# A change to a kernel

A Trainium2 kernel in raw Bass. Each change is traced through the code before it is run; then its result is given, and at the end why.

## The inputs

From the reference program:

~~~python
kernel_name = 'mk_audio_tower_d2_tok_audfeat1024_r4_a8d014'
~~~

The reference program's inputs, by name, type and shape:

~~~text
x: float32 [64, 32, 125]
L0_tok_W: float32 [256, 512]
L0_attn_W_qkv: float32 [256, 4096]
L0_attn_W_out: float32 [2048, 256]
L0_ffn_router_w: float32 [256, 8]
L0_ffn_w1: float32 [8, 256, 704]
L0_ffn_v1: float32 [8, 256, 704]
L0_ffn_w2: float32 [8, 704, 256]
L0_ffn_bias: float32 [256]
L1_attn_w_attn: float32 [256, 768]
L1_attn_b_attn: float32 [768]
L1_attn_la_attn: float32 [256, 16]
L1_attn_lb_attn: float32 [16, 768]
L1_attn_w_proj: float32 [256, 256]
L1_attn_b_proj: float32 [256]
L1_attn_la_proj: float32 [256, 16]
L1_attn_lb_proj: float32 [16, 256]
L1_attn_kv_scale: float32 []
L1_attn_kv_zero_point: float32 []
L1_ffn_W1: float32 [1024, 256]
L1_ffn_b1: float32 [1024]
L1_ffn_W2: float32 [256, 1024]
L1_ffn_b2: float32 [256]
~~~

## The kernel

This version passes the check below. Parts that the changes do not touch are left out, as marked.

~~~python
from contextlib import ExitStack
import concourse.bass as bass
from concourse import mybir
F32 = mybir.dt.float32
BF16 = mybir.dt.bfloat16
I32 = mybir.dt.int32
U32 = mybir.dt.uint32
ALU = mybir.AluOpType
ACT = mybir.ActivationFunctionType
AX = mybir.AxisListType
RMAX = bass.bass_isa.ReduceOp.max
P = 128
B, S, D = 64, 15, 256
T = B * S
NC = 2
TC = T // NC
GRP = 4 * S
NG = T // GRP
GC = NG // NC
GP = 64
NT = T // 120
DK = D // P
# ... lines 23 to 26 left out
WE_COLS = DK * 2 * F + 6 * D
# ... lines 28 to 39 left out
FH = F // 2
# ... lines 41 to 44 left out
def build(nc, a, out):
    ctx = ExitStack()
    with ctx:
        def sb(name, shape, dt=F32):
            return ctx.enter_context(nc.sbuf_tensor(name, shape, dt))
        def sem(name):
            return ctx.enter_context(nc.semaphore(name))
        ps = ctx.enter_context(nc.psum_tensor("ps", [P, 8, 512], F32))
        h = sb("h", [P, DK, T])
        hn_flat = sb("hn", [P, DK * NG * GP])
        hn = hn_flat[:, :].rearrange("p (k g t) -> p k g t", k=DK, g=NG)
# ... lines 56 to 65 left out
            return arena[:, n0:n0 + n]
        QT_AT, KT_AT, PT_AT, V_AT, OT_AT, S_AT = 0, 2048, 2880, 3840, 5888, 7808
        MASK_AT, WQKV_AT, WOUT_AT = 9856, 10816, 11840
        xp = cut(0, 3840).rearrange("p (c k t) -> p c k t", c=NC, k=KT_TOK)
        w_tok = cut(S_AT, 1024).rearrange("p (k d) -> p k d", k=KT_TOK)
# ... lines 71 to 76 stand in the diff
        vB = cut(V_AT, 1024).rearrange("p (g d) -> p g d", g=NG)
        oT = cut(OT_AT, 1920).rearrange("p (r t) -> p r t", r=2)
        sc = cut(S_AT, 2048).rearrange("p (c g r k) -> p c g r k", c=NC, g=GC, r=2)
        mask0 = cut(MASK_AT, 960).rearrange("p (n r k) -> p n r k", n=NPAIR, r=2)
        w_qkv = cut(WQKV_AT, 1024).rearrange("p (k n) -> p k n", k=DK)
        w_out = cut(WOUT_AT, 512).rearrange("p (r n) -> p r n", r=2)
        w_out_last = cut(WQKV_AT, 512).rearrange("p (r n) -> p r n", r=2)
        stat0 = sb("stat0", [P, NC, 3, GC * 2])
        hs = nc.dram_tensor("hs", (T, D), F32, kind="Internal").ap()
        ys = nc.dram_tensor("ys", (TOPK * T + NSLOT * P, D), F32, kind="Internal").ap()
# ... lines 87 to 94 left out
        down_b = hn_flat[:, 0:6 * D]
# ... lines 96 to 126 left out
        zeros = sb("zeros", [P, D])
# ... lines 128 to 138 left out
        before = route_const[:, 0:TT]
# ... lines 140 to 154 left out
        kv_scale, kv_zero, quarter, mask1 = small1[:, 16:17], small1[:, 17:18], small1[:, 18:22], small1[:, 22:37]
# ... lines 156 to 165 left out
        v1B_flat = lay(15744, 4096)
# ... lines 167 to 170 left out
        blocks1 = [part.rearrange("p (i m) -> p i m", i=16) for part in blocks1_parts]
        blocks1_rows = [part.rearrange("p (n k) -> p n k", k=GP) for part in blocks1_parts]
        oT1 = cut(512, 1920).rearrange("p (f t) -> p f t", f=DK)
        w_up = lay(28160, 2048)
        w_down = lay(30208, 2048)
# ... lines 176 to 178 left out
        q_stat = lay(34496, 64)
# ... lines 180 to 182 left out
        mask1_b = cut(3336, 8).bitcast(BF16)[:, 0:S]
# ... lines 184 to 195 left out
        ln_mean, ln_xc_set, ln_sq_set = sem("ln_mean"), sem("ln_xc_set"), sem("ln_sq_set")
        ln_var, ln_sd_set, ln_rs_set, hn_set = sem("ln_var"), sem("ln_sd_set"), sem("ln_rs_set"), sem("hn_set")
        ln_spread = sem("ln_spread")
        qk_done, qk_copied, v_done = sem("qk_done"), sem("qk_copied"), sem("v_done")
        v_copied = [sem("v_copied0"), sem("v_copied1")]
        s_done, s_masked, s_max, s_less = sem("s_done"), sem("s_masked"), sem("s_max"), sem("s_less")
# ... lines 202 to 208 stand in the diff
        places_set, hot_set = sem("places_set"), sem("hot_set")
        before_set, gate_hot_set, gates_turned, gates_set = (
            sem("before_set"), sem("gate_hot_set"), sem("gates_turned"), sem("gates_set"))
        turned_to_slots, rows_in_set, rows_out_set, experts_set = (
            sem("turned_to_slots"), sem("rows_in_set"), sem("rows_out_set"), sem("experts_set"))
# ... lines 214 to 220 left out
        att1_in, small1_in, bv_in, ffn1_in = sem("att1_in"), sem("small1_in"), sem("bv_in"), sem("ffn1_in")
        lora_done, lora_added, lay_zeroed = sem("lora_done"), sem("lora_added"), sem("lay_zeroed")
        late_zeroed = sem("late_zeroed")
        zeros_set, ys_zeroed, token_in, last_hot_set = (
            sem("zeros_set"), sem("ys_zeroed"), sem("token_in"), sem("last_hot_set"))
        y_left = sem("y_left")
# ... lines 227 to 232 stand in the diff
        inv_set = sem("inv_set")
        s1_done, s1_max, s1_less = sem("s1_done"), sem("s1_max"), sem("s1_less")
        prob1_low, k1_half = sem("prob1_low"), sem("k1_half")
        exp1_done, sum1_done, rec1_done, prob1_set = sem("exp1_done"), sem("sum1_done"), sem("rec1_done"), sem("prob1_set")
        t1_done, pt1_copied, pv1_done, ot1_copied = sem("t1_done"), sem("pt1_copied"), sem("pv1_done"), sem("ot1_copied")
        out1_done, h_att1 = sem("out1_done"), sem("h_att1")
        w_max, w_all, w_step, w_rounded, w_q_set = sem("w_max"), sem("w_all"), sem("w_step"), sem("w_rounded"), sem("w_q_set")
# ... lines 240 to 254 left out
        def bank(b, n=TC):
            return ps[:, b, 0:n]
        def mean_bank(l, c):
            return 0 if l == 3 and c == 0 else 4 + c
        def spread_bank(l, c):
            return 1 if l == 3 and c == 0 else 6 + c
        def ln_pe(pe, l, c, wait_h):
            wait_h(pe, c)
            for k in range(DK):
                mm = pe.matmul(bank(mean_bank(l, c)), mean_w[:, :], h[:, k, c * TC:(c + 1) * TC],
                               start=(k == 0), stop=(k == DK - 1))
            mm.then_inc(ln_mean, 1)
        def ln_pe_var(pe, l, c):
            pe.wait_ge(ln_sq_set, 2 * l + c + 1)
            for t in range(4):
                for k in range(DK):
                    mm = pe.matmul(ps[0:TT, spread_bank(l, c), t:t + 1], ln_sq[:, c, k, t * TT:(t + 1) * TT], mean_w[:, 0:1],
                                   start=(k == 0), stop=(k == DK - 1))
            mm.then_inc(ln_var, 1)
        def keep_warm(pe, n, b=7):
            for _ in range(n):
                pe.matmul(bank(b, P), mean_w[:, :], mean_w[:, :], start=True, stop=True)
        def ln_pe_spread(pe, l, c):
            if l == 0 and c == 0:
                pe.wait_ge(ident_in, 16)
            pe.wait_ge(ln_rs_set, 2 * l + c + 1)
            for t in range(4):
                mm = pe.matmul(ps[:, spread_bank(l, c), t * TT:(t + 1) * TT], rstd[:, c, t:t + 1].broadcast_to([TT, P]),
                               ident[0:TT, 0:TT], start=True, stop=True)
            mm.then_inc(ln_spread, 1)
        def ln_dve_center(dve, l, c, wait_h):
            wait_h(dve, c)
            dve.wait_ge(ln_mean, 2 * l + c + 1)
            dve.tensor_tensor(ln_xc[:, c, :, :], h[:, :, c * TC:(c + 1) * TC],
                              bank(mean_bank(l, c)).unsqueeze(1).broadcast_to([P, DK, TC]), ALU.subtract).then_inc(ln_xc_set, 1)
        def ln_dve_invert(dve, l, c):
            dve.wait_ge(ln_sd_set, 2 * l + c + 1)
            dve.reciprocal(rstd[:, c, :], rstd[:, c, :]).then_inc(ln_rs_set, 1)
        def ln_dve_scale(dve, l, c):
            dve.wait_ge(ln_spread, 2 * l + c + 1)
            if l == 0 and c == 0:
                dve.wait_ge(hn_zeroed, 1)
            for k in range(DK):
                norm_out = (hn_dense[:, k, c * TC:(c + 1) * TC].rearrange("p (g t) -> p g t", g=GC) if l % 2
                            else hn[:, k, c * GC:(c + 1) * GC, 0:GRP])
                i = dve.tensor_tensor(norm_out,
                                      ln_xc[:, c, k, :].rearrange("p (g t) -> p g t", g=GC),
                                      bank(6 + c).rearrange("p (g t) -> p g t", g=GC), ALU.mult)
            i.then_inc(hn_set, 1)
        def ln_act_square(act, l, c):
            act.wait_ge(ln_xc_set, 2 * l + c + 1)
            act.activation(ln_sq[:, c, :, :], ln_xc[:, c, :, :], ACT.Square).then_inc(ln_sq_set, 1)
        def ln_act_sqrt(act, l, c):
            act.wait_ge(ln_var, 2 * l + c + 1)
            act.activation(rstd[:, c, :], ps[0:TT, spread_bank(l, c), 0:4], ACT.Sqrt, bias=eps[0:TT, 0:1]).then_inc(ln_sd_set, 1)
# ... lines 310 to 315 left out
        def h_after_moe(eng, c):
# ... lines 317 to 320 left out
        def load_table(act, function):
            n = next(tables)
            act.activation(probe[:, n:n + 1], eps[0:1, :], function)
        block = ctx.enter_context(nc.Block())
        @block.sync
        def _(sp):
# ... lines 327 to 340 left out
            sp.dma_start(ys[0:TOPK * T, :].rearrange("(t p) d -> p t d", p=TT),
                         zeros[0:TT, :].unsqueeze(1).broadcast_to([TT, TOPK * NT, D])).then_inc(ys_zeroed, 16)
# ... lines 343 to 358 left out
            for c in range(NC):
                sp.wait_ge(rows_copied, 2 * (c + 1))
                sp.dma_start(hs[c * TC:(c + 1) * TC, :].rearrange("(t p) d -> p t d", p=TT),
# ... lines 362 to 376 left out
            for c in range(NC):
                for n in range(TOPK):
                    r0 = n * T + c * TC
                    sp.dma_start(y_got[0:TT, n, 4 * c:4 * c + 4, :],
                                 ys[r0:r0 + TC, :].rearrange("(t p) d -> p t d", p=TT)).then_inc(got[c], 16)
            sp.wait_ge(down_done, NSLOT)
            sp.dma_start(b_v, a["b_v"]).then_inc(bv_in, 16)
            sp.dma_start(w_up, a["w_up"]).then_inc(ffn1_in, 16)
            sp.dma_start(w_down, a["w_down"]).then_inc(ffn1_in, 16)
            for c in range(NC):
                for m in range(DK):
                    sp.wait_ge(final[c], m + 1)
                    sp.dma_start(out[:, m, c * TC:(c + 1) * TC], out_sb[:, m, c * TC:(c + 1) * TC]).then_inc(out_done, 16)
            sp.wait_ge(out_done, 16 * NC * DK)
        @block.tensor
        def _(pe):
            pe.wait_ge(ones_set, 3)
            keep_warm(pe, 12)
            for c in range(NC):
                if c == 1:
                    pe.wait_ge(x_late_in, 16)
                for k in range(KT_TOK):
                    if c == 0 and k % 2 == 0:
                        pe.wait_ge(tok_in[k // 2], 32)
                    for m in range(DK):
                        mm = pe.matmul(bank(2 * c + m), w_tok[:, k, m * P:(m + 1) * P], xp[:, c, k, :],
# ... lines 403 to 405 left out
            for c in range(NC):
                ln_pe(pe, 0, c, h_after_tok)
            keep_warm(pe, 4, 0)
            for c in range(NC):
                ln_pe_var(pe, 0, c)
                keep_warm(pe, 4, 0)
                ln_pe_spread(pe, 0, c)
            def project_qk(i, c, first, banks):
                if c == 0:
                    pe.wait_ge(wqkv_in, 16 * i + 16)
                for n in range(3):
# ... lines 417 to 422 left out
                    for k in range(DK):
                        mm = pe.matmul(bank(banks[n]), w_qkv[:, k, col:col + P],
                                       hn[:, k, c * GC:(c + 1) * GC, 0:GRP], start=(k == 0), stop=(k == DK - 1))
                    mm.then_inc(qk_done, 1)
            def scores(i, c, first):
                pe.wait_ge(qk_copied, 6 * i + 3 * c + 3)
                if first and c == 0:
# ... lines 430 to 436 stand in the diff
                            mm = pe.matmul(ps[GP * hq:GP * (hq + 1), 2 + r, g * GRP:(g + 1) * GRP],
                                           qT[HD0 * r:HD0 * (r + 1), c * GC + g, hq, :],
                                           kT[HD0 * r:HD0 * (r + 1), g * GRP:(g + 1) * GRP], start=True, stop=True)
                        if g == GC - 1:
                            mm.then_inc(s_done, 1)
            def values(i):
                for vb in range(2):
                    pe.wait_ge(qk_copied, 6 * i + 2 + vb)
                    for t in range(4):
                        for k in range(DK):
                            mm = pe.matmul(ps[:, 1 - vb, t * P:(t + 1) * P],
                                           hn[:, k, 8 * vb + 2 * t:8 * vb + 2 * t + 2, :],
# ... lines 449 to 459 left out
            def weigh_values(i, n, c, first=False):
# ... lines 461 to 463 left out
                for g in range(GC):
                    if g % 4 == 0:
                        pe.wait_ge(pt_copied, 2 * n + g // 4 + 1)
                        pe.sem_inc(pv_begun, 1)
                    for r in range(2):
                        for hq in range(2):
                            mm = pe.matmul(ps[64 * hq:64 * hq + 64, 6 + r, g * GRP:(g + 1) * GRP],
                                           vB[64 * r:64 * r + 64, c * GC + g, :],
                                           pT[64 * r:64 * r + 64, g, hq * GRP:(hq + 1) * GRP], start=True, stop=True)
                        if g == GC - 1:
                            mm.then_inc(pv_done, 1)
            def project_out(i, n, c, last=False):
                banks = 2 * c if last else 4
# ... lines 477 to 479 left out
                for m in range(DK):
# ... lines 481 to 487 left out
                    for k in range(2):
                        mm = pe.matmul(bank(banks + m), (w_out_last if last else w_out)[:, k, m * P:(m + 1) * P],
                                       oT[:, k, c * TC:(c + 1) * TC], start=(k == 0), stop=(k == 1))
                    mm.then_inc(wo_done, 1)
            def pair(i, first=False):
                if first:
                    pe.wait_ge(hn_set, 1)
# ... lines 495 to 501 left out
                else:
                    pe.wait_ge(hn_set, 2)
# ... lines 504 to 516 left out
            ln_pe(pe, 1, 0, h_after_att0)
# ... lines 518 to 522 left out
            def route_logits(c):
                pe.wait_ge(hn_set, 2 + c + 1)
# ... lines 525 to 529 left out
            def turn_normed(c):
                pe.wait_ge(hn_set, 2 + c + 1)
# ... lines 532 to 567 left out
            to_slots(slice(0, 2), ps[:, 6, 0:2 * NSLOT]).then_inc(turned_to_slots, 1)
            pe.wait_ge(lora_in, 16)
            pe.wait_ge(rows_copied, 2 * NC)
            def low_rank(i, b_at, a_at=0, at=0, n=512):
                part = slice(32 * i, 32 * i + 32)
# ... lines 573 to 582 left out
            to_slots(slice(2, 5), ps[:, 5, 0:3 * NSLOT]).then_inc(gates_turned, 1)
# ... lines 584 to 589 left out
            def up(t, b, e, banks, both=True):
                if both:
                    pe.wait_ge(up_staged, 2 * t + banks[0] // 2 + 1)
# ... lines 593 to 614 left out
            def down(t, b, first=False, both=True):
# ... lines 616 to 624 left out
                for f in range(6):
                    mm = pe.matmul(ps[0:HALF, 6, 0:D], hid_T[:, b, f, 0:HALF],
                                   experts[:, e, W2_AT + f * D:W2_AT + (f + 1) * D], start=(f == 0), stop=(f == 5))
                    if both:
                        mm = pe.matmul(ps[HALF:P, 6, 0:D], hid_T[:, b, f, HALF:P], down_b[:, f * D:(f + 1) * D],
# ... lines 630 to 655 left out
            def add_last(c, n, w):
                rows = HALF if n else P
                pe.wait_ge(y_split, 3 * n + w + 1)
                for m in range(DK):
                    mm = pe.matmul(bank(2 * c + m), y_parts[n][0:rows, w, m * P:(m + 1) * P],
                                   last_hot[0:rows, n, c * TC:(c + 1) * TC], start=(n == 0 and w == 0),
# ... lines 662 to 675 left out
            add_last(0, 0, 0)
            add_last(1, 0, 0)
            down(NSLOT - 1, 0, both=False)
            add_rows(0)
            add_tail(0)
# ... lines 681 to 708 stand in the diff
                                       start=(k == 0), stop=(k == DK - 1))
                    if t % 2:
                        mm.then_inc(v1_done, 1)
            def scores1(u):
                c = u // 2
                if u == 0:
                    pe.wait_ge(lay_zeroed, 5)
                    pe.wait_ge(mask1_set, 1)
# ... lines 717 to 720 left out
                pe.matmul(bank(u).rearrange("p (n k) -> p n k", k=S), ident_b[:, :],
                          mask1_b.unsqueeze(1).broadcast_to([P, 2 * NH1, S]), start=True, stop=False,
                          skip_group_check=True)
                for g in range(4):
                    for f in range(DK):
                        for i in range(4):
                            seq = (4 * u + g) * 4 + i
                            at = (g * DK + f) * GRP
                            mm = pe.matmul(ps[32 * i:32 * i + 32, u, at:at + GRP].rearrange("p (j k) -> p j k", j=4),
# ... lines 730 to 752 left out
            def weigh_values1(u):
# ... lines 754 to 761 left out
                for f in range(DK):
                    for g in range(4):
                        for j in range(4):
                            at = (4 * f + g) * GRP
                            mm = pe.matmul(ps[32 * j:32 * j + 32, 6 + u % 2, at:at + GRP].rearrange("p (s q) -> p s q", s=4),
# ... lines 767 to 770 left out
            def project_out1(c):
                pe.wait_ge(ot1_copied, 2 * c + 2)
                pe.wait_ge(s1_less, 2 * c + 2)
                if c == 0:
                    pe.wait_ge(v1_biased, 4)
                for m in range(DK):
                    for k in range(DK):
# ... lines 778 to 790 stand in the diff
            values1(1)
            turn_probs1(0)
            turn_probs1(1)
            weigh_values1(0)
            weigh_values1(1)
# ... lines 796 to 799 left out
            ln_pe(pe, 3, 0, h_after_att1)
            weigh_values1(3)
            keep_warm(pe, 3, 4)
            project_out1(1)
            keep_warm(pe, 4, 4)
            ln_pe(pe, 3, 1, h_after_att1)
            ln_pe_var(pe, 3, 0)
            keep_warm(pe, 2, 4)
            ln_pe_var(pe, 3, 1)
            ln_pe_spread(pe, 3, 0)
            keep_warm(pe, 2, 4)
            ln_pe_spread(pe, 3, 1)
            pe.wait_ge(w_q_set, 1)
            keep_warm(pe, 5, 4)
            pe.wait_ge(x_range, 1)
            keep_warm(pe, 4, 4)
            pe.wait_ge(x_all, 1)
            keep_warm(pe, 7, 4)
            for m in range(HM):
                for c in range(NC):
# ... lines 820 to 823 left out
                    for k in range(DK):
                        mm = pe.matmul(bank(2 * (m % 4) + c), w_up_q[:, k, m * P:(m + 1) * P],
                                       x_q[:, k, c * TC:(c + 1) * TC], start=(k == 0), stop=(k == DK - 1))
                mm.then_inc(up1_done, 1)
            pe.wait_ge(hid1_set, HM)
            for n in range(2, 5):
                pe.wait_ge(hid_range, 2 * n)
                keep_warm(pe, 16, 0)
            pe.wait_ge(hid_range, 10)
            keep_warm(pe, 2, 0)
            pe.wait_ge(hid_all, 1)
            pe.wait_ge(w_q_set, 2)
            keep_warm(pe, 13, 0)
            for c in range(NC):
                for k in range(0, HM, 2):
                    pe.wait_ge(hid_q_set, c * HM // 2 + k // 2 + 1)
                    for m in range(DK):
                        for k2 in (k, k + 1):
                            mm = pe.matmul(bank(2 * c + m), w_down_q[:, k2, m * P:(m + 1) * P],
                                           hid_q[:, k2, c * TC:(c + 1) * TC], start=(k2 == 0), stop=(k2 == HM - 1))
# ... lines 844 to 846 left out
        def _(act):
            act.wait_ge(ones_set, 3)
            load_table(act, ACT.Sqrt)
            for c in range(NC):
                ln_act_square(act, 0, c)
            for c in range(NC):
                ln_act_sqrt(act, 0, c)
            load_table(act, ACT.Exp)
            def copy_qk(i, c, first, banks):
                for n in range(3):
                    act.wait_ge(qk_done, 6 * i + 3 * c + n + 1)
                    if n == 0:
                        if not (first and c == 0):
                            act.wait_ge(s_done, 4 * i + 2 * c)
                        act.activation(kT, bank(banks[n]), ACT.Copy).then_inc(qk_copied, 1)
                    else:
                        act.activation(qT[:, c * GC:(c + 1) * GC, n - 1, 0:GRP],
                                       bank(banks[n]).rearrange("p (g q) -> p g q", g=GC), ACT.Copy,
                                       scale=HD0 ** -0.5).then_inc(qk_copied, 1)
            def copy_probs(n, first=False):
                for b in range(2):
# ... lines 868 to 870 left out
                    act.activation(pT[:, 4 * b:4 * b + 4, :].rearrange("p g (h q) -> p g h q", h=2),
                                   ps[:, 4 + b, :].rearrange("p (g h q) -> p g h q", g=4, h=2)[:, :, :, 0:GRP],
                                   ACT.Copy).then_inc(pt_copied, 1)
            def exps(i, c):
                act.wait_ge(s_less, 2 * i + c + 1)
                act.activation(sc[:, c, :, :, 0:GRP], sc[:, c, :, :, 0:GRP], ACT.Exp).then_inc(exp_done, 1)
            def copy_values(i, first):
# ... lines 878 to 880 left out
                for half in range(2):
                    for r in range(2):
                        ins = act.activation(
                            vB[64 * r:64 * r + 64, half:8:2, :],
                            ps[64 * half:64 * half + 64, 1, 0:512].rearrange("p (t r d) -> p t r d", t=4, r=2)[:, :, r, :],
                            ACT.Copy)
                ins.then_inc(v_copied[0], 1)
            def copy_out(n, c):
                for r in range(2):
                    act.wait_ge(pv_done, 2 * n + r + 1)
                    act.activation(oT[:, r, c * TC:(c + 1) * TC], bank(6 + r), ACT.Copy).then_inc(ot_copied, 1)
# ... lines 892 to 910 left out
            load_table(act, ACT.Sqrt)
            copy_out(2 * NPAIR - 1, 1)
            def copy_rows(c):
                for n in range(2 * c, 2 * c + 2):
                    act.wait_ge(rows_turned, n + 1)
                    act.activation(hn_rows[0:TT, 2 * n:2 * n + 2, :], ps[0:TT, n, :], ACT.Copy).then_inc(rows_copied, 1)
            ln_act_square(act, 1, 0)
            ln_act_sqrt(act, 1, 0)
            ln_act_square(act, 1, 1)
            ln_act_sqrt(act, 1, 1)
            load_table(act, ACT.Exp)
            copy_rows(0)
            act.wait_ge(route_step, LOGITS_LESS)
            act.activation(prob, prob, ACT.Exp).then_inc(route_exp, 1)
            load_table(act, ACT.Gelu)
            copy_rows(1)
            def copy_x(t, b):
                act.wait_ge(x_turned, t + 1)
                act.activation(x_T[:, b, :, :], bank(7, D), ACT.Copy).then_inc(x_copied, 1)
            def stage_down(t, at=2):
# ... lines 931 to 933 left out
                act.activation(down_b, experts[:, e, W2_AT:W2_AT + 6 * D], ACT.Copy).then_inc(down_staged, 1)
            def expert_tile(t, b, at=2):
                for j in range(2):
                    act.wait_ge(up_done, 4 * t + j + 1)
                    act.activation(hid[:, b, j * FH:(j + 1) * FH], bank(j, FH), ACT.Gelu).then_inc(gelu_done, 1)
# ... lines 939 to 943 left out
            def copy_hidden(t, b):
                act.wait_ge(hid_turned, 2 * t + 1)
                act.activation(hid_T[:, b, 0:4, :], ps[:, 4, :], ACT.Copy).then_inc(hidT_a, 1)
            act.wait_ge(lora_done, 1)
            act.wait_ge(rows_stored, 16 * NC)
            for i in range(4):
                act.activation(deltas[i], ps[:, i, :], ACT.Copy, scale=LORA_SCALE).then_inc(lora_copied, 1)
# ... lines 951 to 954 left out
            expert_tile(1, 1, at=1)
            with act.Fori(1, NSLOT // 2) as u:
                expert_tile(2 * u, 0)
                expert_tile(2 * u + 1, 1)
# ... lines 959 to 979 stand in the diff
                    for r in range(2):
                        ins = act.activation(q1_sets[:, i, 32 * c:32 * c + 32, r, 0:S], src, ACT.Identity,
                                             bias=b_q[:, i, r:r + 1], scale=q_scale[:, r:r + 1])
                    ins.then_inc(qk1_copied, 1)
            def part_keys1(c):
                act.wait_ge(k1_step, 2 * c + 2)
                act.activation(k1[:, 3, :, c * TC:(c + 1) * TC], kq[:, c, :, :], ACT.Copy,
                               scale=quarter[:, 3:4]).then_inc(k1_set, 1)
            def copy_values1(c):
                act.wait_ge(v1_step, 2 * c + 2)
                act.wait_ge(v_zeroed, 4)
                for half in range(2):
                    for r in range(2):
                        i = act.activation(
                            v1B[64 * r:64 * r + 64, GC * c + half:GC * (c + 1):2, :, HD1 * r:HD1 * (r + 1)],
# ... lines 995 to 998 left out
            def exps1(u):
                act.wait_ge(s1_less, u + 1)
                act.activation(sc1[:, u, :, :], sc1[:, u, :, :], ACT.Exp).then_inc(exp1_done, 1)
            def copy_probs1(u):
                for n in range(4) if u < 2 else (0, 2):
                    act.wait_ge(t1_done, 4 * u + n + 1)
                    if u > 1 and n == 0:
                        act.wait_ge(pv1_done, u - 1)
                    act.activation(pT1_banks[:, u % 2, n, :], ps[:, turn_bank(u, n), :], ACT.Copy).then_inc(pt1_copied, 1)
            def copy_out1(u):
                act.wait_ge(pv1_done, u + 1)
# ... lines 1010 to 1020 stand in the diff
            part_keys1(1)
            copy_q1(1)
            copy_values1(0)
            exps1(2)
            exps1(3)
            load_table(act, ACT.Sqrt)
# ... lines 1027 to 1036 left out
            def finish_weights(w, wide_w, wide_q):
                act.wait_ge(w_rounded, w + 1)
                act.activation(wide_q.rearrange("p k n -> p (k n)"), wide_w, ACT.Copy, bias=-MAGIC).then_inc(w_q_set, 1)
            finish_weights(0, w_up, w_up_q)
            ln_act_square(act, 3, 1)
            ln_act_sqrt(act, 3, 0)
            ln_act_sqrt(act, 3, 1)
            load_table(act, ACT.Gelu)
            finish_weights(1, w_down, w_down_q)
            load_table(act, ACT.Gelu)
            act.wait_ge(x_inv, 1)
            for c in range(NC):
                act.activation(x_m[:, :, c * TC:(c + 1) * TC], hn_dense[:, :, c * TC:(c + 1) * TC], ACT.Copy,
                               bias=MAGIC, scale=q_stat[:, 28:29]).then_inc(x_rounded, 1)
            for m in range(HM):
                act.wait_ge(up1_done, m + 1)
                act.activation(hid1[:, m, :].rearrange("p (c t) -> p c t", c=NC),
                               ps[:, 2 * (m % 4):2 * (m % 4) + 2, 0:TC], ACT.Gelu, bias=b_up[:, m:m + 1],
                               scale=q_stat[:, 20:21]).then_inc(hid1_set, 1)
            act.wait_ge(hid_inv, 1)
            for n in range(HM):
                c, m = n // 4, n % 4 * 2
                part = hid1[:, m:m + 2, c * TC:(c + 1) * TC]
                act.activation(part, part, ACT.Copy, bias=MAGIC, scale=q_stat[:, 52:53]).then_inc(hid_rounded, 1)
            for m in range(DK):
# ... lines 1062 to 1064 left out
                act.activation(out_sb[:, m, 0:TC], bank(m), ACT.Copy, scale=q_stat[:, 21:22]).then_inc(out_scaled, 1)
        @block.vector
        def _(dve):
            dve.memset(mean_w[:, :], 1.0 / D).then_inc(ones_set, 1)
            dve.memset(eps[:, :], EPS).then_inc(ones_set, 1)
            dve.memset(hn[:, :, :, GRP:GP], 0.0).then_inc(hn_zeroed, 1)
            dve.wait_ge(pe_in, 16)
            for c in range(NC):
                for m in range(DK):
                    dve.wait_ge(tok_done, 2 * c + m + 1)
                    dve.tensor_tensor(h[:, m, c * TC:(c + 1) * TC].rearrange("p (b s) -> p b s", s=S),
                                      bank(2 * c + m).rearrange("p (b s) -> p b s", s=S),
                                      pe_sb[:, m, :].unsqueeze(1).broadcast_to([P, TC // S, S]),
                                      ALU.add).then_inc(h_added, 1)
            for c in range(NC):
                ln_dve_center(dve, 0, c, h_after_tok)
            for c in range(NC):
                ln_dve_invert(dve, 0, c)
                ln_dve_scale(dve, 0, c)
            def rows(c):
                return sc[:, c, :, :, 0:GRP].rearrange("p g r k -> p (g r) k")
            def stat(c, n):
                return stat0[:, c, n, :].unsqueeze(2).broadcast_to([P, 2 * GC, GRP])
            def mask_and_max(i, c, first):
# ... lines 1089 to 1094 left out
                for r in range(2):
                    dve.wait_ge(s_done, 2 * n + r + 1)
                    dve.tensor_tensor(
                        sc[:, c, :, r, 0:GRP], bank(2 + r).rearrange("p (g k) -> p g k", g=GC),
                        mask0[:, i, r, :].unsqueeze(1).broadcast_to([P, GC, GRP]), ALU.add).then_inc(s_masked, 1)
                dve.wait_ge(s_masked, 2 * n + 2)
                dve.tensor_reduce(stat0[:, c, 0, :], rows(c), AX.X, ALU.max).then_inc(s_max, 1)
                dve.wait_ge(s_max, n + 1)
                dve.tensor_tensor(rows(c), rows(c), stat(c, 0), ALU.subtract).then_inc(s_less, 1)
            def sums(i, c):
                n = 2 * i + c
                dve.wait_ge(exp_done, n + 1)
                dve.tensor_reduce(stat0[:, c, 1, :], rows(c), AX.X, ALU.add).then_inc(sum_done, 1)
# ... lines 1108 to 1119 left out
            def add_out(i, c, last=False):
                n = 2 * i + c
                for m in range(DK):
                    dve.wait_ge(wo_done, 2 * n + m + 1)
                    part = h[:, m, c * TC:(c + 1) * TC]
                    dve.tensor_tensor(part, bank(2 * c + m if last else 4 + m), part, ALU.add).then_inc(h_added, 1)
# ... lines 1126 to 1198 left out
            dve.scalar_tensor_tensor(slot_row, slot_tile, -float(P), slots_f, ALU.mult, ALU.add).then_inc(places_set, 1)
# ... lines 1200 to 1227 left out
            def add_moe(c):
                dve.wait_ge(y_turned, c + 1)
                for m in range(DK):
                    part = h[:, m, c * TC:(c + 1) * TC]
                    dve.scalar_tensor_tensor(part, bank(2 * c + m), moe_bias[:, m:m + 1], part,
                                             ALU.add, ALU.add).then_inc(h_moe, 1)
            def gate_values(t, b):
                for j in range(2):
                    dve.wait_ge(gelu_done, 2 * t + j + 1)
                    dve.wait_ge(up_done, 4 * t + j + 3)
                    part = hid[:, b, j * FH:(j + 1) * FH]
                    dve.tensor_tensor(part, bank(2 + j, FH), part, ALU.mult).then_inc(hid_set, 1)
# ... lines 1240 to 1249 left out
            def stage_up(t, part, e, first=False):
                if not first:
                    dve.wait_ge(up_done, 4 * t - 2 + 2 * part)
                dve.tensor_copy(up_b[:, :, part * F:(part + 1) * F],
                                experts[:, e, 0:DK * 2 * F].rearrange("p (k n) -> p k n", k=DK)
                                [:, :, part * F:(part + 1) * F]).then_inc(up_staged, 1)
# ... lines 1256 to 1273 left out
            for part in range(2):
                stage_up(0, part, e, first=True)
# ... lines 1276 to 1323 left out
            ln_dve_center(dve, 2, 0, h_after_moe)
# ... lines 1325 to 1327 left out
            dve.memset(hn[:, :, :, GRP:GP], 0.0)
            dve.reciprocal(inv_scale, kv_scale).then_inc(inv_set, 1)
            dve.tensor_scalar(q_scale, half, kv_scale, HD1 ** -0.5, ALU.mult, ALU.mult).then_inc(inv_set, 1)
            dve.tensor_scalar(minus_zero, kv_zero, -1.0, None, ALU.mult).then_inc(inv_set, 1)
            add_moe(1)
            dve.wait_ge(inv_set, 3)
# ... lines 1334 to 1349 stand in the diff
                dve.tensor_scalar(part, part, 255.0, MAGIC, ALU.min, ALU.add).then_inc(k1_step, 1)
                dve.wait_ge(k1_step, 2 * c + 1)
                dve.tensor_scalar(part, part, MAGIC, kv_zero, ALU.subtract, ALU.subtract).then_inc(k1_step, 1)
                dve.wait_ge(k1_step, 2 * c + 2)
                for j in range(3):
                    ins = dve.tensor_scalar(k1[:, j, :, c * TC:(c + 1) * TC], part, quarter[:, j:j + 1], None, ALU.mult)
                ins.then_inc(k1_half, 1)
            def bias_values1(c):
                for n in range(2 * c, 2 * c + 2):
                    dve.wait_ge(v1_done, n + 1)
                    dve.scalar_tensor_tensor(v1[:, 2 * n:2 * n + 2, :],
                                             ps[:, value_bank(n), :].rearrange("p (t n) -> p t n", t=2), inv_scale,
                                             b_v_levels.unsqueeze(1).broadcast_to([P, 2, D]),
                                             ALU.mult, ALU.add).then_inc(v1_biased, 1)
            def values1(c):
                part = v1[:, 4 * c:4 * c + 4, :]
                dve.wait_ge(v1_biased, 2 * c + 2)
                dve.tensor_scalar(part, part, 0.0, MAGIC, ALU.max, ALU.add).then_inc(v1_step, 1)
                dve.wait_ge(v1_step, 2 * c + 1)
                dve.tensor_scalar(part, part, MAGIC + 255.0, MAGIC, ALU.min, ALU.subtract).then_inc(v1_step, 1)
            def stats1(u, n):
                return stat1[:, u, n, :].unsqueeze(2).broadcast_to([P, 2 * NH1, S])
            def less_max1(u):
                rows = sc1[:, u, :, :]
                dve.wait_ge(s1_done, u + 1)
                scored = bank(u).rearrange("p (n k) -> p n k", k=S)
                dve.tensor_reduce(stat1[:, u, 0, :], scored, AX.X, ALU.max).then_inc(s1_max, 1)
                dve.wait_ge(s1_max, u + 1)
                dve.tensor_tensor(rows, scored, stats1(u, 0), ALU.subtract).then_inc(s1_less, 1)
            def sums1(u):
                dve.wait_ge(exp1_done, u + 1)
                dve.tensor_reduce(stat1[:, u, 1, :], sc1[:, u, :, :], AX.X, ALU.add).then_inc(sum1_done, 1)
                dve.wait_ge(sum1_done, u + 1)
                dve.reciprocal(stat1[:, u, 2, :], stat1[:, u, 1, :]).then_inc(rec1_done, 1)
            def place_probs1(u):
                dve.wait_ge(t1_done, 4 * u - 4)
                dve.wait_ge(rec1_done, u + 1)
                for i in range(place_split(u)):
                    rows = slice(32 * i, 32 * i + 32)
                    ins = dve.tensor_tensor(blocks1_rows[u % 2][rows, :, S * i:S * i + S], sc1[rows, u, :, :],
                                            stats1(u, 2)[rows], ALU.mult)
# ... lines 1391 to 1399 stand in the diff
            keys1(1)
            sums1(0)
            sums1(1)
            bias_values1(0)
            values1(0)
# ... lines 1405 to 1409 left out
            values1(1)
            sums1(3)
            place_probs1(3)
            def scale_weights(w, wide_w):
                dve.tensor_scalar(wide_w, wide_w, q_stat[:, 6 + w:7 + w], MAGIC, ALU.mult, ALU.add).then_inc(w_step, 1)
            def clip_weights(w, wide_w):
                dve.wait_ge(w_step, 3 + w)
                dve.tensor_scalar(wide_w, wide_w, MAGIC - 127.0, MAGIC + 127.0, ALU.max, ALU.min).then_inc(w_rounded, 1)
# ... lines 1418 to 1422 left out
            def add_out1(c):
                for m in range(DK):
                    dve.wait_ge(out1_done, 2 * c + m + 1)
                    part = h[:, m, c * TC:(c + 1) * TC]
                    dve.scalar_tensor_tensor(part, bank(2 * c + m), b_proj[:, m:m + 1], part, ALU.add, ALU.add)\
                        .then_inc(h_att1, 1)
            def scale_range(c):
                dve.wait_ge(ln_spread, 6 + c + 1)
                dve.tensor_tensor_reduce(hn_dense[:, :, c * TC:(c + 1) * TC], ln_xc[:, c, :, :],
                                         bank(spread_bank(3, c)).unsqueeze(1).broadcast_to([P, DK, TC]),
                                         1.0, -3e38, ALU.mult, ALU.max,
                                         accum_out=q_stat[:, 12 + c:13 + c]).then_inc(hn_set, 1)
            def range_low(c):
                dve.wait_ge(hn_set, 6 + c + 1)
                dve.tensor_reduce(q_stat[:, 14 + c:15 + c], hn_dense[:, :, c * TC:(c + 1) * TC], AX.XY, ALU.min,
# ... lines 1438 to 1441 left out
            ln_dve_center(dve, 3, 0, h_after_att1)
            dve.wait_ge(w_all, 1)
            dve.tensor_scalar(q_stat[:, 4:6], q_stat[:, 2:4], 1.0 / 127.0, 1e-8, ALU.mult, ALU.max).then_inc(w_step, 1)
            dve.wait_ge(w_step, 1)
            dve.reciprocal(q_stat[:, 6:8], q_stat[:, 4:6]).then_inc(w_step, 1)
            dve.wait_ge(w_step, 2)
            scale_weights(0, w_up)
            clip_weights(0, w_up)
            add_out1(1)
            scale_weights(1, w_down)
            ln_dve_center(dve, 3, 1, h_after_att1)
            ln_dve_invert(dve, 3, 0)
            clip_weights(1, w_down)
            scale_range(0)
            ln_dve_invert(dve, 3, 1)
# ... lines 1457 to 1459 left out
            def levels(at, all_reduced, step_sem, inv_sem, factor, w):
                dve.wait_ge(all_reduced, 1)
                n = 0
                def col(i):
                    return q_stat[:, at + i:at + i + 1]
# ... lines 1465 to 1471 left out
                dve.tensor_scalar(col(4), col(3), 255.0, None, ALU.mult).then_inc(inv_sem, 1)
                dve.wait_ge(inv_sem, 1)
                then(dve.tensor_scalar(col(5), col(1), col(4), MAGIC, ALU.mult, ALU.add))
                then(dve.tensor_scalar(col(5), col(5), MAGIC, MAGIC + 255.0, ALU.max, ALU.min))
                then(dve.tensor_scalar(col(6), col(5), -1.0, MAGIC, ALU.mult, ALU.add))
                then(dve.tensor_scalar(col(7), col(6), 255.0, None, ALU.add))
                then(dve.tensor_scalar(col(8), col(2), 1.0 / 255.0, None, ALU.mult))
                then(dve.tensor_tensor(factor, col(8), q_stat[:, 4 + w:5 + w], ALU.mult))
# ... lines 1480 to 1484 left out
            for c in range(NC):
                part = x_q[:, :, c * TC:(c + 1) * TC]
# ... lines 1487 to 1490 left out
                dve.tensor_scalar(part, part, q_stat[:, 31:32], None, ALU.min).then_inc(x_q_set, 1)
            for n in range(5):
                m0, m1 = RANGE_ROWS[n], RANGE_ROWS[n + 1]
                dve.wait_ge(hid1_set, m1)
                dve.tensor_reduce(q_stat[:, 32 + n:33 + n], hid1[:, m0:m1, :], AX.XY, ALU.max).then_inc(hid_range, 1)
# ... lines 1496 to 1501 left out
            def clip_low(n):
                c, m = n // 4, n % 4 * 2
                dve.wait_ge(hid_rounded, n + 1)
                dve.tensor_scalar(hid_q[:, m:m + 2, c * TC:(c + 1) * TC], hid1[:, m:m + 2, c * TC:(c + 1) * TC],
                                  MAGIC, q_stat[:, 54:55], ALU.subtract, ALU.max).then_inc(hid_clipped, 1)
            def clip_high(n):
                c, m = n // 4, n % 4 * 2
                part = hid_q[:, m:m + 2, c * TC:(c + 1) * TC]
                dve.wait_ge(hid_clipped, n + 1)
                dve.tensor_scalar(part, part, q_stat[:, 55:56], None, ALU.min).then_inc(hid_q_set, 1)
# ... lines 1512 to 1517 left out
            for m in range(DK):
                dve.wait_ge(down1_done, DK + m + 1)
                dve.scalar_tensor_tensor(out_sb[:, m, TC:T], bank(2 + m), q_stat[:, 21:22], h[:, m, TC:T],
                                         ALU.mult, ALU.add).then_inc(final[1], 1)
        @block.gpsimd
        def _(pool):
            pool.memset(ones[:, :], 1.0).then_inc(ones_set, 1)
            pool.memset(zeros[:, :], 0.0).then_inc(zeros_set, 1)
# ... lines 1526 to 1528 left out
            pool.memset(qT[:, :, :, GRP:GP], 0.0).then_inc(q_zeroed, 1)
            pool.wait_ge(hn_set, 2)
            pool.memset(sc[:, :, :, :, GRP:GP], 0.0).then_inc(blocks_zeroed, 1)
            def normalise(i, c):
                n = 2 * i + c
                pool.wait_ge(rec_done, n + 1)
                part = sc[:, c, :, :, 0:GRP].rearrange("p g r k -> p (g r) k")
                pool.tensor_tensor(part, part, stat0[:, c, 2, :].unsqueeze(2).broadcast_to([P, 2 * GC, GRP]),
                                   ALU.mult).then_inc(prob_set, 1)
# ... lines 1538 to 1549 left out
            def fold_low_rank(k):
                pool.wait_ge(att1_in, 32)
                pool.wait_ge(lora_copied, 4)
                for part, delta in ((w_att[:, k, 0:2 * D], deltas[k]), (w_att[:, k, 2 * D:3 * D], deltas[2 + k][:, 0:D]),
                                    (w_proj[:, k, :], deltas[2 + k][:, D:2 * D])):
                    pool.tensor_tensor(part, part, delta, ALU.add).then_inc(lora_added, 1)
# ... lines 1556 to 1589 left out
            pool.wait_ge(w_max, 2)
            pool.partition_all_reduce(q_stat[:, 2:4], q_stat[:, 0:2], P, RMAX).then_inc(w_all, 1)
# ... lines 1592 to 1595 left out
            for c in range(NC):
                pool.wait_ge(ln_xc_set, 2 * 3 + c + 1)
                for m in range(DK):
                    part = h[:, m, c * TC:(c + 1) * TC]
                    pool.tensor_scalar(part, part, b_down[:, m:m + 1], None, ALU.add).then_inc(h_biased, 1)
            pool.wait_ge(x_range, 3)
            pool.partition_all_reduce(q_stat[:, 24:26], q_stat[:, 8:10], P, RMAX).then_inc(x_all, 1)
            pool.wait_ge(hid_range, 11)
            pool.partition_all_reduce(q_stat[:, 48:50], q_stat[:, 10:12], P, RMAX).then_inc(hid_all, 1)
            for m in range(DK):
                pool.wait_ge(out_scaled, m + 1)
                part = out_sb[:, m, 0:TC]
                pool.tensor_tensor(part, part, h[:, m, 0:TC], ALU.add).then_inc(final[0], 1)
# ... lines 1609 to 1671 left out
        np.tile(np.arange(P, dtype=np.float32), (TT, 1))], axis=1)
# ... lines 1673 to 1708 left out
~~~

## The check

Each version is built for the chip and then run in the instruction-level simulator with its race detector on. The run must end, and the outputs must be finite and agree with the reference within bounds. A version can fail by a data race, a semaphore race, a deadlock, NaN or inf, wrong values, a read of memory that it has not written, or a refusal by the build. The simulator fills memory that was never written with NaN and refuses most reads of bytes that still belong to an earlier tile.

## Change 1, to the kernel above

~~~diff
--- before.py
+++ after.py
@@ -71,6 +71,7 @@
         pe_sb = sb("pe_sb", [P, DK, S])
         ln_parts = cut(V_AT, 3840).rearrange("p (c w k t) -> p c w k t", c=NC, w=2, k=DK)
         ln_xc, ln_sq = ln_parts[:, :, 0, :, :], ln_parts[:, :, 1, :, :]
+        rstd_row = ln_sq[:, 0, 0, :]
         qT = cut(QT_AT, 2048).rearrange("p (g h q) -> p g h q", g=NG, h=2)
         kT = cut(KT_AT, 480)
         pT = cut(PT_AT, 960).rearrange("p (g q) -> p g q", g=GC)
@@ -202,7 +203,7 @@
         exp_done, sum_done, rec_done, prob_set = sem("exp_done"), sem("sum_done"), sem("rec_done"), sem("prob_set")
         t_done, pt_copied, pv_done, ot_copied = sem("t_done"), sem("pt_copied"), sem("pv_done"), sem("ot_copied")
         wo_done = sem("wo_done")
-        pv_begun, scores_begun = sem("pv_begun"), sem("scores_begun")
+        pv_begun = sem("pv_begun")
         route_in, route_const_in, rows_stored = sem("route_in"), sem("route_const_in"), sem("rows_stored")
         logits_done, rows_turned, rows_copied = sem("logits_done"), sem("rows_turned"), sem("rows_copied")
         route_step, route_exp, count_done = sem("route_step"), sem("route_exp"), sem("count_done")
@@ -227,6 +228,7 @@
         y_split, lora_in, lora_copied, v_zeroed = sem("y_split"), sem("lora_in"), sem("lora_copied"), sem("v_zeroed")
         b_v_set, mask1_set, ident_b_set, pt1_copied_late = (
             sem("b_v_set"), sem("mask1_set"), sem("ident_b_set"), sem("pt1_copied_late"))
+        qk1_scaled, rstd_spread = sem("qk1_scaled"), sem("rstd_spread")
         proj1_done, qk1_copied, k1_step, k1_set = (
             sem("proj1_done"), sem("qk1_copied"), sem("k1_step"), sem("k1_set"))
         v1_done, v1_biased, v1_step, v1_copied = sem("v1_done"), sem("v1_biased"), sem("v1_step"), sem("v1_copied")
@@ -430,7 +432,7 @@
                     pe.wait_ge(q_zeroed, 1)
                 else:
                     pe.wait_ge(s_masked, 4 * i + 2 * c)
-                pe.sem_inc(scores_begun, 1)
+                pe.sem_inc(pv_begun, 1)
                 for g in range(GC):
                     for r in range(2):
                         for hq in range(2):
@@ -681,28 +683,29 @@
             add_rows(1)
             ln_pe(pe, 2, 0, h_after_moe)
             add_tail(1)
-            keep_warm(pe, 3)
-            ln_pe_var(pe, 2, 0)
-            ln_pe(pe, 2, 1, h_after_moe)
-            ln_pe_spread(pe, 2, 0)
-            keep_warm(pe, 6, 0)
-            ln_pe_var(pe, 2, 1)
             pe.wait_ge(lora_added, 6)
             def project_qk1(c, places):
-                pe.wait_ge(hn_set, 4 + c + 1)
+                if c == 0:
+                    pe.wait_ge(ln_xc_set, 2 * 2 + 1)
+                else:
+                    pe.wait_ge(hn_set, 4 + c + 1)
                 for i in places:
                     n = (i + 2) % 4
                     if c == 1 and i >= 2:
                         pe.wait_ge(qk1_copied, 4 + i - 1)
                     for k in range(DK):
                         mm = pe.matmul(bank(i if c == 0 else 5 + 2 * (i % 2)), w_att[:, k, n * P:(n + 1) * P],
-                                       hn[:, k, c * GC:(c + 1) * GC, 0:GRP], start=(k == 0), stop=(k == DK - 1))
+                                       hn[:, k, c * GC:(c + 1) * GC, 0:GRP] if c else ln_xc[:, c, k, :],
+                                       start=(k == 0), stop=(k == DK - 1))
                     mm.then_inc(proj1_done, 1)
             def values1(c):
                 pe.wait_ge(hn_set, 4 + c + 1)
                 if c == 1:
                     pe.wait_ge(s1_less, 2)
                 for t in range(4 * c, 4 * c + 4):
+                    if t == 2:
+                        ln_pe_spread(pe, 2, 1)
+                        pe.wait_ge(qk1_scaled, 2)
                     for k in range(DK):
                         mm = pe.matmul(ps[:, value_bank(t // 2), (t % 2) * D:(t % 2 + 1) * D],
                                        hn[:, k, 2 * t:2 * t + 2, :], w_att[:, k, 2 * D:3 * D],
@@ -778,13 +781,17 @@
                         mm = pe.matmul(bank(2 * c + m), w_proj[:, k, m * P:(m + 1) * P], oT1[:, k, c * TC:(c + 1) * TC],
                                        start=(k == 0), stop=(k == DK - 1))
                     mm.then_inc(out1_done, 1)
-            project_qk1(0, range(2))
-            ln_pe_spread(pe, 2, 1)
-            project_qk1(0, range(2, 4))
-            project_qk1(1, range(2))
+            project_qk1(0, [0])
+            ln_pe_var(pe, 2, 0)
+            project_qk1(0, [1])
+            ln_pe(pe, 2, 1, h_after_moe)
+            ln_pe_spread(pe, 2, 0)
+            project_qk1(0, [2, 3])
+            ln_pe_var(pe, 2, 1)
+            values1(0)
             scores1(0)
             scores1(1)
-            values1(0)
+            project_qk1(1, range(2))
             project_qk1(1, range(2, 4))
             scores1(2)
             scores1(3)
@@ -959,21 +966,26 @@
             expert_tile(NSLOT - 1, 0, at=3)
             copy_hidden(NSLOT - 1, 0)
             load_table(act, ACT.Sqrt)
+            def zero_values(places):
+                for n in places:
+                    act.activation(v1B_flat[:, n * 1024:(n + 1) * 1024].rearrange("p (r d) -> p r d", d=D),
+                                   zeros[:, :].unsqueeze(1).broadcast_to([P, 4, D]), ACT.Copy).then_inc(v_zeroed, 1)
             ln_act_square(act, 2, 0)
+            zero_values([0])
             ln_act_sqrt(act, 2, 0)
+            zero_values([1, 2, 3])
             ln_act_square(act, 2, 1)
-            ln_act_sqrt(act, 2, 1)
-            for n in range(4):
-                act.activation(v1B_flat[:, n * 1024:(n + 1) * 1024].rearrange("p (r d) -> p r d", d=D),
-                               zeros[:, :].unsqueeze(1).broadcast_to([P, 4, D]), ACT.Copy).then_inc(v_zeroed, 1)
             def copy_k1(c):
                 for i in range(2):
+                    if c == 0:
+                        act.wait_ge(qk1_scaled, 1)
                     act.wait_ge(proj1_done, 4 * c + i + 1)
                     act.activation(kq[:, c, i, :], bank(i if c == 0 else 5 + 2 * i), ACT.Relu,
                                    bias=b_k[:, i:i + 1], scale=inv_scale).then_inc(qk1_copied, 1)
             def copy_q1(c):
                 if c == 0:
                     act.wait_ge(lay_zeroed, 1)
+                    act.wait_ge(qk1_scaled, 2)
                 for i in range(2):
                     act.wait_ge(proj1_done, 4 * c + i + 3)
                     src = bank(2 + i if c == 0 else 5 + 2 * i).rearrange("p (s q) -> p s q", q=S)
@@ -1010,11 +1022,14 @@
                 act.activation(oT1[:, :, u * 4 * GRP:(u + 1) * 4 * GRP],
                                bank(6 + u % 2).rearrange("p (f t) -> p f t", f=DK), ACT.Copy,
                                scale=kv_scale).then_inc(ot1_copied, 1)
-            load_table(act, ACT.Exp)
+            act.wait_ge(ln_spread, 2 * 2 + 1)
+            act.activation(rstd_row, bank(spread_bank(2, 0)), ACT.Copy).then_inc(rstd_spread, 1)
             act.wait_ge(inv_set, 6)
             copy_k1(0)
+            ln_act_sqrt(act, 2, 1)
             copy_q1(0)
             part_keys1(0)
+            load_table(act, ACT.Exp)
             copy_k1(1)
             exps1(0)
             exps1(1)
@@ -1334,16 +1349,25 @@
             for f in range(DK):
                 dve.tensor_scalar(b_q[:, f, :], q_scale, b_qk[:, f:f + 1], None, ALU.mult).then_inc(inv_set, 1)
             dve.tensor_scalar(b_k, b_qk[:, 2:4], inv_scale, kv_zero, ALU.mult, ALU.add).then_inc(inv_set, 1)
+            def range_weights(w, wide_w):
+                dve.wait_ge(ffn1_in, 32)
+                dve.tensor_reduce(q_stat[:, w:w + 1], wide_w, AX.X, ALU.max, apply_absolute_value=True).then_inc(w_max, 1)
+            def scale_projected(banks):
+                part = ps[:, banks, 0:TC]
+                dve.tensor_tensor(part, part, rstd_row.unsqueeze(1).broadcast_to([P, DK, TC]),
+                                  ALU.mult).then_inc(qk1_scaled, 1)
+            range_weights(0, w_up)
             ln_dve_invert(dve, 2, 0)
+            range_weights(1, w_down)
             ln_dve_center(dve, 2, 1, h_after_moe)
             dve.tensor_copy(mask1_b, mask1).then_inc(mask1_set, 1)
             ln_dve_scale(dve, 2, 0)
-            def range_weights(w, wide_w):
-                dve.wait_ge(ffn1_in, 32)
-                dve.tensor_reduce(q_stat[:, w:w + 1], wide_w, AX.X, ALU.max, apply_absolute_value=True).then_inc(w_max, 1)
+            dve.wait_ge(rstd_spread, 1)
+            dve.wait_ge(proj1_done, 2)
+            scale_projected(slice(0, 2))
+            dve.wait_ge(proj1_done, 4)
+            scale_projected(slice(2, 4))
             ln_dve_invert(dve, 2, 1)
-            range_weights(0, w_up)
-            ln_dve_scale(dve, 2, 1)
             def keys1(c):
                 part = kq[:, c, :, :]
                 dve.wait_ge(qk1_copied, 4 * c + 2)
@@ -1391,9 +1415,9 @@
                 ins.then_inc(prob1_set, 1)
             dve.wait_ge(inv_set, 6)
             keys1(0)
+            ln_dve_scale(dve, 2, 1)
             dve.wait_ge(bv_in, 16)
             dve.tensor_scalar(b_v_levels, b_v, inv_scale, kv_zero, ALU.mult, ALU.add).then_inc(b_v_set, 1)
-            range_weights(1, w_down)
             dve.wait_ge(b_v_set, 1)
             less_max1(0)
             less_max1(1)
~~~

### Trace

1. Hunks in diff order.
- Adds `rstd_row = ln_sq[:, 0, 0, :]`, an arena view [128, 480].
- Drops `scores_begun`; adds `qk1_scaled` and `rstd_spread`.
- `scores` now increments `pv_begun`.
- PE tail of layer 2: warm-up and the LN calls are taken out ahead of `lora_added`. `project_qk1(0)` reads `ln_xc` on `ln_xc_set >= 5`. `values1` gains a spread and a wait at t == 2.
- PE call order: projections, LN parts, `values1(0)`, scores, then `project_qk1(1, ...)`.
- ACT: zeroing of `v1B_flat` is split and earlier; `copy_k1(0)` and `copy_q1(0)` wait on `qk1_scaled`; a copy of bank 6 to `rstd_row`; a later `ln_act_sqrt(2, 1)` and Exp load.
- DVE: `range_weights` earlier; `scale_projected` on banks 0-3; `ln_dve_scale(2, 1)` after `keys1(0)`; the old second `range_weights` goes.

2. Addresses of `rstd_row`. T = 960, TC = 480. `ln_parts` starts at 3840 with c stride 2·2·480 = 1920, so `ln_xc[:, 0]` is 3840..4800, `ln_sq[:, 0]` is 4800..5760, and `rstd_row` is 4800..5280. Does the write meet a live reader? The reader of `ln_sq[:, 0]` is `ln_pe_var(2, 0)`. It leads to `ln_var`, ACT's sqrt, DVE's reciprocal, `ln_rs_set`, PE's spread and `ln_spread = 5`. The copy waits with `act.wait_ge(ln_spread, 2 * 2 + 1)`, so the chain closes it. The next writer, `ln_act_square(act, 3, 0)`, comes after ACT's own `act.wait_ge(qk1_scaled, 2)`, by which both DVE reads are done. Of the printed layer-3 arena names, `oT1` (512..2432) and `mask1_b` (3336..3344) miss it; some other views are left out.

3. `pv_begun`. Could a waiter now be satisfied early? `scores_begun` is deleted, so nothing waits on that name. All printed uses of `pv_begun` are PE increments; no printed line waits on it. One semaphore goes and two come, a net of one; the total cannot be formed.

4. PE, first projection. `project_qk1(0, [0])` writes bank 0 after `ln_xc_set >= 5`. Bank 0 was read by `add_moe(0)`. `ln_dve_center(2, 0)` waits `h_after_moe` before it raises `ln_xc_set`, so those reads are done; bank 1 closes likewise. Banks 2 and 3 were read by `add_moe(1)`. `project_qk1(0, [2, 3])` follows `ln_pe(pe, 2, 1, h_after_moe)`, whose wait covers chunk 1. The bodies of the `h_after_moe` waits are left out, but the mean of `h` would be wrong already in the passing kernel without them.

5. Arithmetic. Layer 2's norm is `ln_xc * bank(6 + c)`, with no weight or bias. The projection contracts over features on partitions, and the factor depends only on the token in the free dim. So W·(xc·r) = (W·xc)·r. Token order of `ln_xc[:, c, k, :]` and of `hn[:, k, 8 groups, 0:60]` is the same 480. Bias is added only later, in `copy_k1`/`copy_q1`. Values agree apart from rounding.

6. Operand legality of `scale_projected`: `ps[:, 0:2, 0:480]` times an SBUF row, written in place as fp32. The Trainium skill (PSUM) allows one PSUM tensor input for VectorE and 4-byte writes. Both hold. The write is elementwise at the same addresses. `copy_k1(0)` waits `qk1_scaled >= 1` and `copy_q1(0)` waits 2, so ACT reads scaled data and does not share a bank with the DVE write. PE may write banks 2 and 3 while DVE scales 0 and 1: different banks.

7. Deadlock trace.
- PE: projection 0; var(2,0) on `ln_sq_set` 5; projection 1; mean(2,1); spread(2,0) on `ln_rs_set` 5; projections 2 and 3; var(2,1) on `ln_sq_set` 6; values at t = 0, 1 on `hn_set` 5; spread(2,1) on `ln_rs_set` 6; `qk1_scaled` 2.
- ACT: square(2,0); sqrt(2,0) on `ln_var` 5; square(2,1) on `ln_xc_set` 6; row copy on `ln_spread` 5; K copies on `qk1_scaled` 1; sqrt(2,1) on `ln_var` 6; Q copies; part keys.
- DVE: ranges and invert(2,0) on `ln_sd_set` 5; center(2,1) on `ln_mean` 6; scale(2,0) gives `hn_set` 5; scaling on `proj1_done` 2, then 4; invert(2,1) on `ln_sd_set` 6; `keys1(0)`; scale(2,1) on `ln_spread` 6.
Each awaited count stands earlier on its producer: `ln_sd_set` 6 needs ACT past `copy_k1(0)`, which needs only the first scaling, already before `ln_dve_invert(dve, 2, 1)`. `ffn1_in` comes behind SP's wait for `down_done`, which is earlier work. No cycle.

8. Later order. PE runs `scores1(0)` and `scores1(1)`, then `project_qk1(1, [0, 1])` on `hn_set` 6. DVE raises `hn_set` 6 before `less_max1(0)`. ACT's `copy_k1(1)` waits `proj1_done` 5 and 6, and `keys1(1)` follows `less_max1(1)`, whose scores precede the projection. Banks 5 and 7 were read by center(2,1) and scale(2,1), both before `hn_set` 6. Scores in banks 0 and 1 follow the K copies through K's own production. This closes.

9. `values1(0)` banks. `value_bank` is left out. Banks 0-3 are in use, 5 and 7 hold chunk 1's LN, so 4 and 6 fit. Bank 4 was read by center(2,0), done. Bank 6 is read by DVE's scale (ordered by `hn_set` 5) and ACT's row copy. The wait `pe.wait_ge(qk1_scaled, 2)` at t == 2 covers the latter, because DVE waited `rstd_spread` first. That matches bank 4 for t = 0, 1 and bank 6 after; the order cannot be proved from printed lines.

10. ACT and DVE on bank 6. Both the row copy and `ln_dve_scale(2, 0)` are released by `ln_spread >= 5`, and nothing orders them. Both are reads, so no bytes differ by order. Yet the Trainium skill (PSUM) says that two engines reading one bank and quadrant at once raise a collision too. Is it a race here? A detector working on conflicting accesses needs a write; one that checks bank occupancy would object. It stays an open risk, and would be the first fault.

11. Zeroing. `zero_values([0])` writes lay 15744..16768 after `ln_xc_set` 5, which follows `y_turned` 1 and so the last `down`. PE's `add_tail(1)` may still run; whether its operands lie there is left out. The parts 1-3 follow `ln_var` 5, after `add_tail(1)` in PE order. `v_zeroed` still totals 4 for `act.wait_ge(v_zeroed, 4)`.

12. `range_weights` early: it waits `ffn1_in` 32, writes `q_stat` columns 0 and 1, and `w_max` still reaches 2. SP loaded those weights after `down_done`, so the `lay` space is free.

13. Weighing. Counts, dependencies and arithmetic close. The riskiest new access is the ACT read of bank 6 before `values1` reuses it, closed by `pe.wait_ge(qk1_scaled, 2)`. The unordered pair of reads of bank 6 is the remaining doubt. A pass is the forecast.

Verdict before the run: it passes the check (chance of passing: 66 in 100).

### Result

The version failed with a data race.

~~~text
PsumBankConflict: PSUM bank conflict (core 0): Activation READ(ps) and the earlier DVE READ(ps) both use PSUM bank 6, partitions 0-31, and nothing orders them: the earlier instruction is DVE instruction #411 and engine Activation is only synchronized with DVE instructions through #408.
Prior Instruction I-3642 : DVE TensorTensor out=[dt.float32@hn_set+1024:[[2048, 128], [64, 8], [1, 60]]] in=[dt.float32@arena_set+4320:[[12352, 128], [1, 480]], dt.float32@ps_set+3072:[[4096, 128], [1, 480]]] op=AluOpType.mult  update:S[hn_set]++1
Current Instruction I-2802 : ACT Activation wait:S[ln_spread]>=5 out=[dt.float32@arena_set+4800:[[12352, 128], [1, 480]]] in=[dt.float32@ps_set+3072:[[4096, 128], [1, 480]], 0, 1, 0] func=ActivationFunctionType.Copy  update:S[rstd_spread]++1
~~~

## Trying a fix

Step 10 found this fault. DVE #411, the `k = 1` multiply of `ln_dve_scale(2, 0)`, and ACT I-2802, the copy into `rstd_row`, both read bank 6. Both need only `ln_spread` 5; ACT is synchronized through DVE #408. The copy has to wait for `hn_set` 5.

~~~diff
--- before.py
+++ after.py
@@ -1023,5 +1023,5 @@
                                bank(6 + u % 2).rearrange("p (f t) -> p f t", f=DK), ACT.Copy,
                                scale=kv_scale).then_inc(ot1_copied, 1)
-            act.wait_ge(ln_spread, 2 * 2 + 1)
+            act.wait_ge(hn_set, 2 * 2 + 1)
             act.activation(rstd_row, bank(spread_bank(2, 0)), ACT.Copy).then_inc(rstd_spread, 1)
             act.wait_ge(inv_set, 6)
~~~

`hn_set` 5 is raised by DVE's last read of bank 6 in that scale, and DVE has itself waited for `ln_spread` 5, so PE's write and its reads of `ln_sq` stay ordered before the copy. No cycle arises: the scale needs `ln_mean` 6, `ln_sd_set` 5 and `ln_spread` 5, none behind the copy. No semaphore or space is added. The remaining risk is a later fault in the left-out bank maps, arena views or waits of `scores1`. Chance of passing: 82 in 100.

The patched version passed the check.

The run confirms that ordering the copy after `hn_set` 5 passes the check; the patched version was not run on a chip. The patch cures the fault and gives up only the copy's overlap with the scale. "The copy has to wait for `hn_set` 5" is too strong: `dve.wait_ge(rstd_spread, 1)` placed before `ln_dve_scale(dve, 2, 0)` would order the same two reads the other way round.

## Why change 1 failed

The rule that decides the case is in the Trainium skill's PSUM page: two engines on one bank and quadrant at once collide, reads against reads included. Before the change ACT read bank 6 here only in `ln_act_sqrt(act, 2, 0)`, and DVE's read came behind it through `ln_sd_set`, `ln_rs_set` and `ln_spread`.

A chip is exposed too (not run): the page measured ScalarE-read with VectorE-read raising `PSUM_COLLISION` on 20 of 20 executes with overlapping streams, and colliding readers mostly got wrong data. In the failing version both reads are released by one semaphore value and nothing keeps them apart, so they can overlap.

The trace in hindsight. Step 10 found the exact pair and cited the rule, then left it open with "Both are reads, so no bytes differ by order" and "A detector working on conflicting accesses needs a write". It allowed that a check of bank occupancy would object, yet kept the pair as a risk and not as a fault. Step 13 then weighed a broken rule as a doubt. Its "Counts, dependencies and arithmetic close" was false, since this pair had no order, and it called the ACT read riskiest for PE's later reuse instead of for DVE's read.

Step 9 treats the bank 6 reads only as hazards for PE's later write; its ordering by `qk1_scaled` is sound but concerns another pair. Step 2 likewise cleared only the SBUF bytes of `rstd_row`. Step 8's "K's own production" covers the score banks by a chain it does not quote: `copy_k1(0)` raises `qk1_copied`, `keys1(0)` waits on it and raises `k1_step`, and `part_keys1` waits on `k1_step`. The PE wait that would end this chain is not printed; the patched version passed with these lines unchanged.

To carry over. When a change adds an engine's access to a PSUM bank that another engine also accesses, require an order between the two wherever they touch the same bank and quadrant, even if both only read. Two accesses released by the same semaphore value, as here, have no order from that wait.
